# A change to a kernel

A Trainium2 kernel in Tile for eight cores. Each change is traced through the code before it is run; then its result is given, and at the end why.

## The inputs

From the reference program:

~~~python
kernel_name = 'mk_macaron_d1_jaxref_r8_08ded8'
~~~

The reference program's inputs, by name, type and shape, before any split over the cores:

~~~text
L0_attn_x: bfloat16 [8, 512, 256]
L0_attn_w_q: bfloat16 [256, 2048]
L0_attn_w_kv: bfloat16 [256, 1024]
L0_attn_w_dense: bfloat16 [2048, 256]
L0_ffn_sim_matrix: bfloat16 [256, 16]
L0_ffn_gates: bfloat16 [16]
L0_ffn_q_proj: bfloat16 [16, 256, 128]
L0_ffn_k_proj: bfloat16 [16, 256, 128]
L0_ffn_v_proj: bfloat16 [16, 256, 128]
L0_ffn_o_proj: bfloat16 [16, 128, 256]
~~~

## The kernel

This version passes the check below. Parts that the changes do not touch are left out, as marked.

~~~python
from concourse import mybir, bass
from concourse.libnrt import PhysicalAddress, get_dma_mask_from_physical, logical_to_physical_core_id
F32 = mybir.dt.float32
BF = mybir.dt.bfloat16
FP16 = mybir.dt.float16
FR = mybir.dt.float32r
A = mybir.ActivationFunctionType
OP = mybir.AluOpType
AX = mybir.AxisListType
P = 128
T = 4
C = 256
E = 16
H = 128
S = 512
GROUPS = 4
HPG = 4
HEADS = 16
EPS = 1e-5
SCALE = 128.0 ** -0.5
NEG = -1.0e30
NX = 6
LN2 = 0.6931471805599453
def input_shard_spec():
    return {"L0_attn_x": (("core_a", "core_b", "hbm"), None, None)}
def kernel(tc, ins, outs):
# ... lines 27 to 29 left out
    with tc.sbuf_pool(name="const", bufs=1) as cp, tc.sbuf_pool(name="work", bufs=1) as wp, tc.sbuf_pool(name="rot", bufs=2) as rp, tc.psum_pool(name="ps", bufs=1) as pp, tc.tile_pool(name="dr", bufs=1, space=bass.MemoryType.DRAM) as dp:
        TAGS = {"U": 2, "B": 2, "C": 2, "D": 2}
        def ps(shape=(P, 512), dt=F32, name="ps", tag="C"):
            return pp.tile(list(shape), dt, name=name, tag=tag, bufs=TAGS[tag])
        x0 = cp.tile([P, T, C], BF, name="x0")
        nc.sync.dma_start(out=x0[:], in_=x_in[0].rearrange("(t p) c -> p t c", p=P))
        sim = cp.tile([P, 2, E], BF, name="sim")
        nc.scalar.dma_start(out=sim[:], in_=ins["L0_ffn_sim_matrix"][:, :].rearrange("(p t) e -> p t e", t=2))
        gat = cp.tile([P, E], BF, name="gat")
        nc.scalar.dma_start(out=gat[:], in_=ins["L0_ffn_gates"][:].partition_broadcast(P))
        W = cp.tile([P, 3, E, 2, H], BF, name="W", tag="sh")
# ... lines 41 to 44 left out
        O = cp.tile([P, E, C], BF, name="O")
        nc.sync.dma_start(out=O[:], in_=ins["L0_ffn_o_proj"][:, :, :].rearrange("e h c -> h e c"))
        Wq = cp.tile([P, 2, HEADS * H], BF, name="Wq")
        nc.sync.dma_start(out=Wq[:], in_=ins["L0_attn_w_q"][:, :].rearrange("(p t) e -> p t e", t=2))
        Wkv = cp.tile([P, 2, 2 * GROUPS * H], BF, name="Wkv")
        nc.sync.dma_start(out=Wkv[:], in_=ins["L0_attn_w_kv"][:, :].rearrange("(p t) e -> p t e", t=2))
        Wd = cp.tile([P, HEADS, C], BF, name="Wd")
        nc.sync.dma_start(out=Wd[:], in_=ins["L0_attn_w_dense"][:, :].rearrange("(h d) c -> d h c", d=P))
        nc.scalar.preload_act_table_set("natural_log_exp_and_others")
        idf = cp.tile([P, P], F32, name="idf")
        nc.gpsimd.memset(idf[:], 0.0)
        nc.gpsimd.affine_select(idf[:], idf[:], pattern=[[1, P]], compare_op=OP.not_equal, fill=1.0, base=0, channel_multiplier=-1)
        idb = cp.tile([P, P], BF, name="idb")
        nc.gpsimd.tensor_copy(idb[:], idf[:])
        idh = cp.tile([P, P], FP16, name="idh")
        nc.gpsimd.tensor_copy(idh[:], idf[:])
        maskn = cp.tile([P, P], BF, name="maskn")
        nc.gpsimd.memset(maskn[:], 0.0)
        nc.gpsimd.affine_select(maskn[:], maskn[:], pattern=[[-1, P]], compare_op=OP.is_ge, fill=NEG, base=0, channel_multiplier=1)
        ones = cp.tile([P, P], F32, name="ones")
        nc.gpsimd.memset(ones[:], 1.0)
        oneb = cp.tile([P, 1], BF, name="oneb")
        nc.gpsimd.memset(oneb[:], 1.0)
        b10 = cp.tile([P, 1], F32, name="b10")
        nc.gpsimd.memset(b10[:], 10.0 * LN2)
        epsb = cp.tile([P, 1], F32, name="epsb")
        nc.gpsimd.memset(epsb[:], EPS)
        sel = cp.tile([E, 6, P], FP16, name="sel")
        nc.gpsimd.memset(sel[:], 0.0)
        nc.gpsimd.affine_select(sel[:], sel[:], pattern=[[-1, 6], [0, P]], compare_op=OP.not_equal, fill=1.0, base=0, channel_multiplier=1)
        def bc_t(ap, n):
            return ap.unsqueeze(1).to_broadcast([P, n, E])
        def bc_e(ap, n):
            return ap.unsqueeze(2).to_broadcast([P, n, E])
        def ln_moments(src, nm, tiles):
            n = len(tiles)
            mv = wp.tile([P, n, 2], F32, name=f"mv_{nm}")
            for k, i in enumerate(tiles):
                st = rp.tile([P, 6], F32, name=f"st_{nm}", tag="bnst", bufs=4)
                nc.vector.bn_stats(st[:], src[:, i, :])
                nc.vector.bn_aggr(mv[:, k, :], st[:])
            return mv
        def ln_scales(mv, nm, n):
            vv = wp.tile([P, 2, n], F32, name=f"vv_{nm}")
            nc.vector.tensor_scalar(vv[:, 0, :], mv[:, :, 1], EPS, None, OP.add)
            rv = wp.tile([P, n], F32, name=f"rv_{nm}")
            nc.vector.reciprocal(rv[:], vv[:, 0, :])
            nc.vector.scalar_tensor_tensor(rv[:], mv[:, :, 1], float(C), rv[:], OP.mult, OP.mult)
            nc.vector.tensor_scalar(vv[:, 1, :], rv[:], 1e-24, float(2.0 ** 50), OP.max, OP.mult)
            ee = wp.tile([P, 2, n], F32, name=f"ee_{nm}")
            nc.scalar.activation(ee[:], vv[:], A.Ln)
            nc.scalar.activation(ee[:], ee[:], A.Exp, scale=-0.5)
            return ee
        def route_steps(raw, mv, ee, nm, first, n):
            r2 = wp.tile([P, n, E], F32, name=f"r2_{nm}")
            if first:
                for i in range(n):
                    nc.vector.scalar_tensor_tensor(r2[:, i, :], simst[:, 1, :], mv[:, i, 0:1], raw[:, i, :], OP.mult, OP.subtract)
                nc.vector.tensor_tensor(r2[:], r2[:], bc_t(isim[:], n), OP.mult)
            else:
                nc.vector.scalar_tensor_tensor(r2[:], raw, -1.0, bc_t(isim[:], n), OP.mult, OP.mult)
            if nm == "a0":
                finish_sig()
            f = wp.tile([P, n], F32, name=f"f_{nm}")
            if first:
                nc.vector.scalar_tensor_tensor(f[:], ee[:, 1, :], -float(2.0 ** 25), ee[:, 0, :], OP.mult, OP.mult)
            else:
                nc.vector.tensor_scalar(f[:], ee[:, 1, :], -float(2.0 ** 25), None, OP.mult)
            L = wp.tile([P, n, E], F32, name=f"L_{nm}")
            for i in range(n):
                nc.vector.scalar_tensor_tensor(L[:, i, :], r2[:, i, :], f[:, i:i + 1], sig[:], OP.mult, OP.subtract)
            top = wp.tile([P, n, 8], F32, name=f"top_{nm}")
            for i in range(n):
                nc.vector.max(top[:, i, :], L[:, i, :])
            mp = wp.tile([P, n], F32, name=f"mp_{nm}")
            nc.vector.tensor_scalar(mp[:], top[:, :, 0], 0.0, None, OP.max)
            G = wp.tile([P, n, E], F32, name=f"G_{nm}")
            nc.vector.scalar_tensor_tensor(G[:], L[:], 0.0, bc_e(mp[:], n), OP.max, OP.subtract)
            w = wp.tile([P, n, E], F32, name=f"w_{nm}")
            nc.scalar.activation(w[:], G[:], A.Exp)
            yield
            ina = wp.tile([P, n], F32, name=f"ina_{nm}")
            nc.vector.tensor_scalar(ina[:], top[:, :, 0], 0.0, None, OP.is_le)
            fb = wp.tile([P, n, E], F32, name=f"fb_{nm}")
            nc.vector.memset(top[:, :, 2:8], 3.0e38)
            for i in range(n):
                nc.vector.match_replace(fb[:, i, :], in_to_replace=top[:, i, :], in_values=L[:, i, :], imm_value=1.0e38)
            nc.vector.scalar_tensor_tensor(fb[:], fb[:], 1.0e38, bc_e(ina[:], n), OP.is_equal, OP.mult)
            nc.vector.scalar_tensor_tensor(w[:], L[:], 0.0, w[:], OP.is_gt, OP.mult)
            nc.vector.tensor_tensor(w[:], w[:], fb[:], OP.max)
            rs = wp.tile([P, n], F32, name=f"rs_{nm}")
            nc.vector.tensor_reduce(rs[:], w[:], axis=AX.X, op=OP.add)
            nc.vector.reciprocal(rs[:], rs[:])
            yield w, rs
        x0T = wp.tile([P, 2, S], BF, name="x0T")
        raw1 = [None, None]
        def x0_turn(p, tag):
            pt = ps((P, 2, 2, P), BF, name="x0T_ps", tag=tag)
            for u in range(2):
                for t in range(2):
                    nc.tensor.transpose(pt[:, t, u, :], x0[:, 2 * p + u, t::2], idb[:])
            return pt
        def x0_copy(p, pt):
            nc.scalar.copy(x0T[:, :, p * 256:(p + 1) * 256], pt[:].rearrange("p t u k -> p t (u k)"))
        def x0_raw(p, tag):
            raw1[p] = r = ps((P, 2, E), F32, name="raw1", tag=tag)
            for u in range(2):
                i = 2 * p + u
                for t in range(2):
                    nc.tensor.matmul(r[:, u, :], lhsT=x0T[:, t, i * P:(i + 1) * P], rhs=sim[:, t, :], start=(t == 0), stop=(t == 1))
        ET = mybir.EngineType
        ms = tc.manual_schedule(engines={ET.PE, ET.Activation, ET.DVE})
        ms.__enter__()
        simf = cp.tile([P, 2, 2, E], F32, name="simf")
        nc.vector.tensor_tensor(simf[:, :, 0, :], sim[:], sim[:], OP.mult)
        nc.vector.tensor_copy(simf[:, :, 1, :], sim[:])
        pt0 = x0_turn(0, "C")
# ... lines 162 to 166 left out
        pt1 = x0_turn(1, "D")
        mv0 = ln_moments(x0, "a0", (0, 1))
        simst = cp.tile([P, 2, E], F32, name="simst")
        nc.vector.tensor_scalar(simst[:, 0, :], cs_ps[:, 0:E], 1e-24, None, OP.max)
        nc.vector.tensor_copy(simst[:, 1, :], cs_ps[:, E:2 * E])
        isim = cp.tile([P, E], F32, name="isim")
        nc.scalar.activation(isim[:], simst[:, 0, :], A.Ln, scale=float(2.0 ** 20))
        nc.scalar.activation(isim[:], isim[:], A.Exp, scale=-0.5, bias=b10[:])
        sig = cp.tile([P, E], F32, name="sig")
        def scales0():
            ee = ln_scales(mv0, "a0", 2)
            nc.vector.tensor_scalar(sig[:], gat[:], -1.0, 80.0, OP.mult, OP.min)
            nc.scalar.activation(sig[:], sig[:], A.Exp)
            nc.scalar.copy(x0T[:, :, 256:512], pt1[:].rearrange("p t u k -> p t (u k)"))
            return ee
        def finish_sig():
            nc.vector.tensor_scalar(sig[:], sig[:], 1.0, None, OP.add)
            nc.vector.reciprocal(sig[:], sig[:])
        st1 = [(mv0, scales0()), None]
        wr1 = wp.tile([P, T, E], F32, name="wr1")
        wm1 = wp.tile([P, T, E], F32, name="wm1")
        wh1 = wp.tile([P, T, E], F32, name="wh1")
        def route1(p):
            mv, ee = st1[p]
            steps = route_steps(raw1[p][:], mv, ee, f"a{p}", True, 2)
            next(steps)
            yield
            w1, rs = next(steps)
            sl = slice(2 * p, 2 * p + 2)
            for u in range(2):
                nc.vector.tensor_scalar(wr1[:, 2 * p + u], w1[:, u], rs[:, u:u + 1], ee[:, 0, u:u + 1], OP.mult, OP.mult)
            yield
            nc.vector.scalar_tensor_tensor(wm1[:, sl], wr1[:, sl], -1.0, bc_e(mv[:, :, 0], 2), OP.mult, OP.mult)
            nc.vector.scalar_tensor_tensor(wh1[:, sl], w1[:], 0.5, bc_e(rs[:], 2), OP.mult, OP.mult)
        ra = route1(0)
        next(ra)
        next(ra)
        csw_ps = ps(name="csw_ps")
        def csw_in(e4):
            for e in range(4 * e4, 4 * e4 + 4):
                for j in range(3):
                    for t in range(2):
                        nc.tensor.matmul(csw_ps[:, j * E + e:j * E + e + 1], lhsT=W[:, j, e, t, :], rhs=oneb[:], start=(t == 0), stop=(t == 1))
        f1 = wp.tile([P, 4096], F32, name="f1")
        acc = f1[:, 0:1536].rearrange("p (t c) -> p t c", t=T)
        accP = f1[:, 1536:3072].rearrange("p (t c) -> p t c", t=T)
        x1P = f1[:, 3072:4096].rearrange("p (t c) -> p t c", t=T)
        pool_first = [True] * T
        def qkv_unit(i, e, first):
            pt = ps((P, 3, H), F32, name="P_ps", tag="UBD"[e % 3] if i < 2 else "UB"[e % 2])
            for t in range(2):
                nc.tensor.matmul(pt[:], lhsT=x0T[:, t, i * P:(i + 1) * P], rhs=W[:, :, e, t, :], start=(t == 0), stop=(t == 1))
            pf = pt[:].rearrange("p j h -> p (j h)")
            ws = wr1[:, i, e:e + 1]
            if e % 3 == 1 or (e in (6, 15) and i == 0) or (e in (9, 15) and i == 1):
                if pool_first[i]:
                    nc.scalar.activation(accP[:, i, :], pf, A.Copy, scale=ws)
                    pool_first[i] = False
                else:
                    tmp = rp.tile([P, 3 * H], F32, name="tmpP", tag="tmpP", bufs=4)
                    nc.scalar.activation(tmp[:], pf, A.Copy, scale=ws)
                    nc.gpsimd.tensor_tensor(accP[:, i, :], accP[:, i, :], tmp[:], OP.add)
            elif first:
                nc.scalar.activation(acc[:, i, :], pf, A.Copy, scale=ws)
            else:
                nc.vector.scalar_tensor_tensor(acc[:, i, :], pf, ws, acc[:, i, :], OP.mult, OP.add)
        qT1 = wp.tile([P, S], F32, name="qT1")
        kT1 = wp.tile([P, S], F32, name="kT1")
        def mean_corr(i):
            cp_ = ps((P, 3 * H), F32, name="corr_ps", tag="CD"[i % 2])
            nc.tensor.matmul(cp_[:], lhsT=wmT[:, i * P:(i + 1) * P], rhs=cswT[:], start=True, stop=True)
            return cp_
        def mean_first(p):
            for i in (2 * p, 2 * p + 1):
                nc.scalar.copy(accP[:, i, :], mean_corr(i)[:])
                pool_first[i] = False
        def qkv_finish(i):
            if i < 2:
                nc.vector.tensor_tensor(acc[:, i, :], mean_corr(i)[:], acc[:, i, :], OP.add)
            nc.vector.tensor_tensor(acc[:, i, :], accP[:, i, :], acc[:, i, :], OP.add)
            tp = ps((P, 2, P), F32, name="qkT_ps", tag="CD"[i % 2])
            for j in range(2):
                nc.tensor.transpose(tp[:, j, :], acc[:, i, j * H:(j + 1) * H], idf[:])
            nc.scalar.copy(qT1[:, i * P:(i + 1) * P], tp[:, 0, :])
            nc.scalar.copy(kT1[:, i * P:(i + 1) * P], tp[:, 1, :])
        def softmax_rows(sc, L, pdst, nm, norm=True):
            mx = rp.tile([P, 1], F32, name=f"smx_{nm}", tag="smx", bufs=8)
            nc.vector.tensor_reduce(mx[:], sc[:, 0:L], axis=AX.X, op=OP.max)
            nc.vector.tensor_scalar(mx[:], mx[:], -SCALE, None, OP.mult)
            sm = rp.tile([P, 1], F32, name=f"ssm_{nm}", tag="ssm", bufs=8)
            nc.scalar.activation(pdst, sc[:, 0:L], A.Exp, bias=mx[:], scale=SCALE, accum_out=sm[:])
            nc.vector.reciprocal(sm[:], sm[:])
            if norm:
                nc.vector.tensor_scalar(pdst, pdst, sm[:], None, OP.mult)
            return sm
        aoTh = wp.tile([P, S], BF, name="aoTh")
        aoTl = wp.tile([P, S], BF, name="aoTl")
        def ffn1_attn(i):
            L = (i + 1) * P
            sc = ps(name="sc1", tag="CD"[i % 2])
            if i:
                nc.tensor.matmul(sc[:, 0:i * P], lhsT=qT1[:, i * P:(i + 1) * P], rhs=kT1[:, 0:i * P], start=True, stop=True)
            nc.tensor.matmul(sc[:, i * P:L], lhsT=qT1[:, i * P:(i + 1) * P], rhs=kT1[:, i * P:L], start=True, stop=False)
            nc.tensor.matmul(sc[:, i * P:L], lhsT=idb[:], rhs=maskn[:], start=False, stop=True)
            pr = rp.tile([P, S], F32, name="pr1", tag="pr1", bufs=2)
            rs = softmax_rows(sc, L, pr[:, 0:L], "f1", norm=False)
            nc.vector.tensor_scalar(wh1[:, i, :], wh1[:, i, :], rs[:], None, OP.mult)
            ptp = ps((P, T, P), F32, name="PT1_ps", tag="CD"[i % 2])
            for j in range(i + 1):
                nc.tensor.transpose(ptp[:, j, :], pr[:, j * P:(j + 1) * P], idf[:])
            pts = rp.tile([P, T, P], F32, name="PT1", tag="PT1", bufs=2)
            nc.scalar.copy(pts[:, 0:i + 1, :], ptp[:, 0:i + 1, :])
            ao = ps((P, P), F32, name="ao1", tag="CD"[i % 2])
            for j in range(i + 1):
                nc.tensor.matmul(ao[:], lhsT=acc[:, j, 2 * H:3 * H], rhs=pts[:, j, :], start=(j == 0), stop=(j == i))
            nc.scalar.copy(aoTh[:, i * P:(i + 1) * P], ao[:])
            nc.vector.tensor_tensor(aoTl[:, i * P:(i + 1) * P], ao[:], aoTh[:, i * P:(i + 1) * P], OP.subtract)
        x1 = wp.tile([P, T, C], F32, name="x1")
        def ffn1_o(i):
            firstP = True
            first = True
            for e2 in range(E // 2):
                pt = ps((P, 2, C), F32, name="o1_ps", tag="UC"[e2 % 2] if i >= 2 else "UB"[e2 % 2])
                rhs = O[:, 2 * e2:2 * e2 + 2, :]
                nc.tensor.matmul(pt[:], lhsT=aoTh[:, i * P:(i + 1) * P], rhs=rhs, start=True, stop=False)
                nc.tensor.matmul(pt[:], lhsT=aoTl[:, i * P:(i + 1) * P], rhs=rhs, start=False, stop=True)
                for u in range(2):
                    e = 2 * e2 + u
                    ws = wh1[:, i, e:e + 1]
                    if e2 in (1, 3, 5):
                        if firstP:
                            nc.scalar.activation(x1P[:, i, :], pt[:, u, :], A.Copy, scale=ws)
                            firstP = False
                        else:
                            tmp = rp.tile([P, C], F32, name="tmpO", tag="tmpP", bufs=4)
                            nc.scalar.activation(tmp[:], pt[:, u, :], A.Copy, scale=ws)
                            nc.gpsimd.tensor_tensor(x1P[:, i, :], x1P[:, i, :], tmp[:], OP.add)
                    elif first:
                        nc.vector.scalar_tensor_tensor(x1[:, i, :], pt[:, u, :], ws, x0[:, i, :], OP.mult, OP.add)
                        first = False
                    else:
                        nc.vector.scalar_tensor_tensor(x1[:, i, :], pt[:, u, :], ws, x1[:, i, :], OP.mult, OP.add)
                yield
            nc.vector.tensor_tensor(x1[:, i, :], x1[:, i, :], x1P[:, i, :], OP.add)
        def g_qkv(p):
            for e in range(E):
                for i in (2 * p, 2 * p + 1):
                    qkv_unit(i, e, e == 0)
                    yield
        def g_chain(p):
            if p == 0:
                wm_in(p)
            for i in (2 * p, 2 * p + 1):
                qkv_finish(i)
                yield
            for i in (2 * p, 2 * p + 1):
                ffn1_attn(i)
                yield
        def g_o(p):
            for i in (2 * p, 2 * p + 1):
                yield from ffn1_o(i)
        def run(*gens):
            lists = [(g, n) for g, n in gens]
            total = max(n for _, n in lists)
            done = [0] * len(lists)
            for k in range(total):
                for q, (g, n) in enumerate(lists):
                    while done[q] * total < (k + 1) * n:
                        done[q] += 1
                        next(g, None)
            for g, _ in lists:
                for _ in g:
                    pass
        def seq(*gens):
            for g in gens:
                yield from g
        q0 = g_qkv(0)
        def units(n):
            for _ in range(n):
                next(q0)
        units(6)
        csw_in(0)
        x0_raw(1, "C")
        ms.__exit__(None, None, None)
        tc.no_sync_barrier()
        with tc.manual_schedule(engines={ET.PE}):
            units(2)
            mv1 = ln_moments(x0, "a1", (2, 3))
            st1[1] = (mv1, ln_scales(mv1, "a1", 2))
            units(4)
            rb = route1(1)
            next(rb)
            csw_in(1)
            units(2)
            next(rb)
            units(6)
            for r in (ra, rb):
                next(r, None)
            csw_in(2)
            units(12)
            csw_in(3)
        wmT = wp.tile([E, S], FR, name="wmT")
        csw = wp.tile([P, 3 * E], F32, name="csw")
        nc.scalar.copy(csw[:], csw_ps[:, 0:3 * E])
        cswT_ps = ps((E, 3 * H), F32, name="cswT_ps")
        for j in range(3):
            nc.tensor.transpose(cswT_ps[:, j * H:(j + 1) * H], csw[:, j * E:(j + 1) * E], idf[:])
        cswT = wp.tile([E, 3 * H], FR, name="cswT")
        nc.scalar.copy(cswT[:], cswT_ps[:])
        def wm_in(p):
            wmT_ps = ps((E, 2, P), F32, name="wmT_ps")
            for u in range(2):
                nc.tensor.transpose(wmT_ps[:, u, :], wm1[:, 2 * p + u, :], idf[:])
            nc.scalar.copy(wmT[:, p * 256:(p + 1) * 256], wmT_ps[:].rearrange("p u k -> p (u k)"))
        run((g_chain(0), 4))
        wm_in(1)
        mean_first(1)
        run((g_qkv(1), 32))
        xnT = wp.tile([P, 2, S], FP16, name="xnT")
        kT = wp.tile([P, GROUPS, S], FP16, name="kT")
        V = wp.tile([P, T, GROUPS, H + 1], FP16, name="V")
        nc.gpsimd.memset(V[:, :, :, H:H + 1], 1.0)
        ctxT = wp.tile([P, 2, HEADS, 256], FP16, name="ctxT")
        x2 = wp.tile([P, T, C], F32, name="x2")
        rsall = wp.tile([P, T, HEADS], F32, name="rsall")
        def attn_in(p, tag):
            tl = (2 * p, 2 * p + 1)
            mv2 = wp.tile([P, 2, 2], F32, name=f"mv_b{p}")
            rstd = wp.tile([P, 2], F32, name=f"rstd_b{p}")
            for u, i in enumerate(tl):
                st = rp.tile([P, 6], F32, name=f"st_b{p}", tag="bnst", bufs=4)
                nc.vector.bn_stats(st[:], x1[:, i, :])
                nc.vector.bn_aggr(mv2[:, u, :], st[:])
            nc.scalar.activation(rstd[:], mv2[:, :, 1], A.Ln, bias=epsb[:])
            nc.scalar.activation(rstd[:], rstd[:], A.Exp, scale=-0.5)
            pt = ps((P, 2, 2, P), FP16, name="xnT_ps", tag=tag)
            for u, i in enumerate(tl):
                xn = rp.tile([P, C], FP16, name="xn2", tag="xn2", bufs=2)
                nc.vector.tensor_scalar(xn[:], x1[:, i, :], mv2[:, u, 0:1], rstd[:, u:u + 1], OP.subtract, OP.mult)
                for t in range(2):
                    nc.tensor.transpose(pt[:, t, u, :], xn[:, t::2], idh[:])
            sl = slice(p * 256, (p + 1) * 256)
            nc.scalar.copy(xnT[:, :, sl], pt[:].rearrange("p t u k -> p t (u k)"))
            for g2 in range(GROUPS // 2):
                pt = ps((P, 2, 256), F32, name="k_ps", tag=tag)
                for u in range(2):
                    g = 2 * g2 + u
                    for t in range(2):
                        nc.tensor.matmul(pt[:, u, :], lhsT=Wkv[:, t, g * H:(g + 1) * H], rhs=xnT[:, t, sl], start=(t == 0), stop=(t == 1))
                nc.scalar.copy(kT[:, 2 * g2:2 * g2 + 2, sl], pt[:])
                yield
            for i in tl:
                pt = ps((P, GROUPS, H), F32, name="v_ps", tag=tag)
                for t in range(2):
                    nc.tensor.matmul(pt[:], lhsT=xnT[:, t, i * P:(i + 1) * P], rhs=Wkv[:, t, GROUPS * H:2 * GROUPS * H], start=(t == 0), stop=(t == 1))
                nc.vector.tensor_copy(V[:, i, :, 0:H], pt[:])
        class Heads:
            def __init__(self, p, h0):
                self.p, self.h0, self.g = p, h0, h0 // HPG
                self.sl = slice(p * 256, (p + 1) * 256)
            def q(self):
                qp = ps((P, 2, 256), F32, name="q_ps", tag="D")
                for u in range(2):
                    h = self.h0 + u
                    for t in range(2):
                        nc.tensor.matmul(qp[:, u, :], lhsT=Wq[:, t, h * H:(h + 1) * H], rhs=xnT[:, t, self.sl], start=(t == 0), stop=(t == 1))
                self.qh = rp.tile([P, 2, 256], FP16, name="qh", tag="qh", bufs=3)
                (nc.vector.tensor_copy if self.p else nc.scalar.copy)(self.qh[:], qp[:])
            def scores(self):
                nj = 2 * self.p + 2
                self.PT = PT = rp.tile([P, 4, 2, 256], FP16, name="PT", tag="PT", bufs=3)
                for j in range(nj):
                    sc = ps((P, 2, 256), F32, name="sc", tag="B")
                    q0 = 0 if j < nj - 1 else P
                    for u in range(2):
                        nc.tensor.matmul(sc[:, u, q0:], lhsT=kT[:, self.g, j * P:(j + 1) * P], rhs=self.qh[:, u, q0:], start=True, stop=True)
                    nc.scalar.activation(PT[:, j, :, q0:], sc[:, :, q0:], A.Exp, scale=SCALE)
                    if j >= nj - 2:
                        nc.gpsimd.affine_select(PT[:, j, :, q0:q0 + P], PT[:, j, :, q0:q0 + P], pattern=[[0, 2], [1, P]], compare_op=OP.is_ge, fill=0.0, base=0, channel_multiplier=-1)
            def av(self):
                h0 = self.h0
                self.ctx = rp.tile([P, 2, 2, H], FP16, name="ctx", tag="ctx", bufs=4)
                for u2 in range(2):
                    i = 2 * self.p + u2
                    av = ps((P, 2, H + 1), F32, name="av_ps", tag="C")
                    for u in range(2):
                        for j in range(i + 1):
                            nc.tensor.matmul(av[:, u, :], lhsT=self.PT[:, j, u, u2 * P:(u2 + 1) * P], rhs=V[:, j, self.g, :], start=(j == 0), stop=(j == i))
                    rs = rsall[:, i, h0:h0 + 2]
                    nc.vector.reciprocal(rs, av[:, :, H])
                    nc.vector.tensor_tensor(self.ctx[:, :, u2, :], av[:, :, 0:H], rs.unsqueeze(2).to_broadcast([P, 2, H]), OP.mult)
            def out(self):
                if self.p == 0 or self.h0 < HEADS - 4:
                    nc.sync.dma_start_transpose(out=ctxT[:, self.p, self.h0:self.h0 + 2, :].rearrange("d u (a k) -> d (u a) k", a=2), in_=self.ctx[:].rearrange("k u a d -> k (u a d)"))
                    return
                tp = ps((P, 2, 2, P), FP16, name="ctxT_ps", tag="D")
                for u2 in range(2):
                    for u in range(2):
                        nc.tensor.transpose(tp[:, u, u2, :], self.ctx[:, u, u2, :], idh[:])
                dst = ctxT[:, self.p, self.h0:self.h0 + 2, :]
                src = tp[:].rearrange("p u a k -> p u (a k)")
                nc.vector.tensor_copy(dst, src)
        def g_heads(p):
            hs = [Heads(p, h0) for h0 in range(0, HEADS, 2)]
            n = len(hs)
            for k in range(n + 3):
                if k < n:
                    hs[k].q()
                if 0 <= k - 1 < n:
                    hs[k - 1].scores()
                if 0 <= k - 2 < n:
                    hs[k - 2].av()
                if 0 <= k - 3 < n:
                    hs[k - 3].out()
                yield
        def dense_mm(i, tag="U", heads=range(HEADS), pt=None):
            if pt is None:
                pt = ps((P, C), F32, name="d_ps", tag=tag)
            for h in heads:
                nc.tensor.matmul(pt[:], lhsT=ctxT[:, i // 2, h, i % 2 * P:(i % 2 + 1) * P], rhs=Wd[:, h, :], start=(h == 0), stop=(h == HEADS - 1))
            return pt
        def dense_add(i, pt):
            nc.vector.tensor_tensor(x2[:, i, :], pt[:], x1[:, i, :], OP.add)
        def dense(i):
            dense_add(i, dense_mm(i))
        xhT = wp.tile([P, 2, S], FP16, name="xhT")
        xlT = wp.tile([P, 2, S], FP16, name="xlT")
        wT = wp.tile([E, 2, 256], FP16, name="wT")
        wbc = [wp.tile([P, E, 256], FP16, name=f"wbc{p}") for p in range(2)]
        wdr = [dp.tile([E, 256], FP16, name=f"wdr{p}") for p in range(2)]
        def ffn2_route(p):
            tl = (2 * p, 2 * p + 1)
            mv3 = ln_moments(x2, f"c{p}", tl)
            ee3 = ln_scales(mv3, f"c{p}", 2)
            raw3 = ps((P, 2, E), F32, name="raw3", tag="U")
            pts = [ps((P, 2, 2, P), FP16, name="xhT_ps", tag="U"), ps((P, 2, 2, P), FP16, name="xlT_ps", tag="U")]
            sl = slice(p * 256, (p + 1) * 256)
            for u, i in enumerate(tl):
                xf = rp.tile([P, C], F32, name="xf3", tag="xf3", bufs=2)
                nc.vector.tensor_scalar(xf[:], x2[:, i, :], mv3[:, u, 0:1], ee3[:, 0, u:u + 1], OP.subtract, OP.mult)
                xh = rp.tile([P, C], FP16, name="xh3", tag="xh3", bufs=2)
                nc.scalar.copy(xh[:], xf[:])
                xl = rp.tile([P, C], FP16, name="xl3", tag="xl3", bufs=2)
                nc.vector.tensor_tensor(xl[:], xf[:], xh[:], OP.subtract)
                for t in range(2):
                    nc.tensor.transpose(pts[0][:, t, u, :], xh[:, t::2], idh[:])
                    nc.tensor.transpose(pts[1][:, t, u, :], xl[:, t::2], idh[:])
            nc.scalar.copy(xhT[:, :, sl], pts[0][:].rearrange("p t u k -> p t (u k)"))
            nc.vector.tensor_copy(xlT[:, :, sl], pts[1][:].rearrange("p t u k -> p t (u k)"))
            for u, i in enumerate(tl):
                n = 0
                for src in (xhT, xlT):
                    for t in range(2):
                        nc.tensor.matmul(raw3[:, u, :], lhsT=src[:, t, i * P:(i + 1) * P], rhs=sim[:, t, :], start=(n == 0), stop=(n == 3))
                        n += 1
            w3, rs3 = list(route_steps(raw3[:], mv3, ee3, f"c{p}", False, 2))[-1]
            nc.vector.tensor_tensor(w3[:], w3[:], bc_e(rs3[:], 2), OP.mult)
            wT_ps = ps((E, 256), F32, name="wT_ps", tag="U")
            for u in range(2):
                nc.tensor.transpose(wT_ps[:, u * P:(u + 1) * P], w3[:, u, :], idf[:])
            nc.vector.tensor_copy(wT[:, p, :], wT_ps[:])
            e0 = 6 if p else 0
            nc.scalar.dma_start(out=wdr[p][e0:E], in_=wT[e0:E, p, :])
            for ea, eb in ((e0, 6), (6, E)):
                if ea < eb:
                    nc.scalar.dma_start(out=wbc[p][:, ea:eb], in_=wdr[p][ea:eb].partition_broadcast(P))
            for e in range(0, e0, 2):
                bp = ps((P, 2, 256), F32, name="wbc_ps", tag="U")
                for u in range(2):
                    nc.tensor.matmul(bp[:, u, :], lhsT=sel[:, e + u, :], rhs=wT[:, p, :], start=True, stop=True)
                nc.scalar.copy(wbc[p][:, e:e + 2, :], bp[:])
        qT3 = wp.tile([P, S], FR, name="qT3")
        kT3 = wp.tile([P, S], FR, name="kT3")
        V3 = wp.tile([P, T, H], FP16, name="V3")
        def x_tile(p, e):
            X = rp.tile([P, 2, 256], FP16, name="X3", tag="X3", bufs=NX)
            x_fill(X, p, e)
            return X
        def x_fill(X, p, e):
            nc.vector.tensor_tensor(X[:], xhT[:, :, p * 256:(p + 1) * 256], wbc[p][:, e, :].unsqueeze(1).to_broadcast([P, 2, 256]), OP.mult)
        def ffn2_qkv(p, pre=(), late=0):
            rest = []
            def v_mm(e, X):
                for t in range(2):
                    for u in range(2):
                        nc.tensor.matmul(vp[:, u, :], lhsT=X[:, t, u * P:(u + 1) * P], rhs=W[:, 2, e, t, :], start=e == 0 and t == 0 and u == 0, stop=e == E - 1 and t == 1, skip_group_check=True)
            sl = slice(p * 256, (p + 1) * 256)
            qk = ps((P, 2, 256), F32, name="qk3_ps", tag="D" if p == 0 else "B")
            vp = ps((P, 2, H), F32, name="v3_ps", tag="D" if p == 0 else "B")
            for e in range(E):
                X = pre[e] if e < len(pre) else x_tile(p, e)
                for t in range(2):
                    st, sp = (e == 0 and t == 0), (e == E - 1 and t == 1)
                    for j in range(2):
                        nc.tensor.matmul(qk[:, j, :], lhsT=W[:, j, e, t, :], rhs=X[:, t, :], start=st and j == 0, stop=sp, skip_group_check=True)
                if e < E - late:
                    v_mm(e, X)
                else:
                    rest.append((e, X))
                yield
            nc.scalar.copy(qT3[:, sl], qk[:, 0, :])
            nc.vector.tensor_copy(kT3[:, sl], qk[:, 1, :])
            if late:
                yield
            for e, X in rest:
                v_mm(e, X)
            nc.scalar.copy(V3[:, 2 * p:2 * p + 2, :], vp[:])
            yield
        xo = wp.tile([P, T, C], BF, name="xo")
        def ffn2_out(i):
            p, u = i // 2, i % 2
            L = (i + 1) * P
            sc = ps(name="sc3")
            if i:
                nc.tensor.matmul(sc[:, 0:i * P], lhsT=qT3[:, i * P:(i + 1) * P], rhs=kT3[:, 0:i * P], start=True, stop=True)
            nc.tensor.matmul(sc[:, i * P:L], lhsT=qT3[:, i * P:(i + 1) * P], rhs=kT3[:, i * P:L], start=True, stop=False)
            nc.tensor.matmul(sc[:, i * P:L], lhsT=idb[:], rhs=maskn[:], start=False, stop=True)
            pr = rp.tile([P, S], FP16, name="pr3", tag="pr3", bufs=2)
# ... lines 585 to 590 left out
            pts = rp.tile([P, T, P], FP16, name="PT3", tag="PT3", bufs=2)
# ... lines 592 to 596 left out
            aoT = rp.tile([P, P], FP16, name="aoT3", tag="aoT3", bufs=2)
# ... lines 598 to 600 left out
            for q4 in range(4):
                wa = rp.tile([P, 4, P], FP16, name="wa3", tag="wa3", bufs=4)
# ... lines 603 to 609 left out
        def exact_attention():
            def head(g, hh):
# ... lines 612 to 614 left out
                qh = rp.tile([P, 2, 256], FP16, name="qhx", tag="qh", bufs=3)
                qv = qh[:].rearrange("p a b -> p (a b)")
                nc.scalar.copy(qv, pt[:])
                for i in range(T):
                    L = (i + 1) * P
                    sc = ps(name="scx")
                    if i:
                        nc.tensor.matmul(sc[:, 0:i * P], lhsT=qv[:, i * P:(i + 1) * P], rhs=kT[:, bass.ds(g, 1), 0:i * P], start=True, stop=True)
                    nc.tensor.matmul(sc[:, i * P:L], lhsT=qv[:, i * P:(i + 1) * P], rhs=kT[:, bass.ds(g, 1), i * P:L], start=True, stop=False)
                    nc.tensor.matmul(sc[:, i * P:L], lhsT=idb[:], rhs=maskn[:], start=False, stop=True)
                    pr = rp.tile([P, S], FP16, name="prx", tag="pr3", bufs=2)
                    softmax_rows(sc, L, pr[:, 0:L], "x")
                    tp = ps((P, T, P), FP16, name="PTx_ps")
                    for j in range(i + 1):
                        nc.tensor.transpose(tp[:, j, :], pr[:, j * P:(j + 1) * P], idh[:])
                    pts = rp.tile([P, T, P], FP16, name="PTx", tag="PT3", bufs=2)
                    nc.scalar.copy(pts[:, 0:i + 1, :], tp[:, 0:i + 1, :])
                    ct = ps((P, P), F32, name="ctx_psx")
                    for j in range(i + 1):
                        nc.tensor.matmul(ct[:], lhsT=V[:, j, bass.ds(g, 1), 0:H], rhs=pts[:, j, :], start=(j == 0), stop=(j == i))
                    nc.vector.tensor_copy(ctxT[:, i // 2, bass.ds(g * HPG + hh, 1), i % 2 * P:(i % 2 + 1) * P], ct[:].unsqueeze(1))
            with tc.For_i(0, GROUPS) as g:
                with tc.For_i(0, HPG) as hh:
                    head(g, hh)
            with tc.For_i(0, 2) as p:
                with tc.For_i(0, 2) as u:
                    pt = ps((P, C), F32, name="dx_ps")
                    for h in range(HEADS):
                        nc.tensor.matmul(pt[:], lhsT=ctxT[:, bass.ds(p, 1), h, bass.ds(u * P, P)], rhs=Wd[:, h, :], start=(h == 0), stop=(h == HEADS - 1))
                    nc.vector.tensor_tensor(x2[:, bass.ds(2 * p + u, 1), :], pt[:].unsqueeze(1), x1[:, bass.ds(2 * p + u, 1), :], OP.add)
            ffn2_route(0)
            for e, X in enumerate(pre):
                x_fill(X, 0, e)
        a1 = wp.tile([P, T * HEADS], F32, name="rng1")
        a2 = wp.tile([P, 1], F32, name="rng2")
        fi = wp.tile([1, 1], mybir.dt.int32, name="rng")
        def range_rows():
            rv = rsall[:].rearrange("p t h -> p (t h)")
            nc.vector.tensor_scalar(a1[:], rv, 0.0, None, OP.is_gt)
            nc.vector.scalar_tensor_tensor(a1[:], rv, 256.0, a1[:], OP.is_le, OP.mult)
            nc.vector.tensor_reduce(a2[:], a1[:], axis=AX.X, op=OP.min)
        def range_count():
            fp = ps((1, 1), F32, name="rng_ps")
            nc.tensor.matmul(fp[:], lhsT=a2[:], rhs=ones[:, 0:1], start=True, stop=True)
            nc.vector.tensor_copy(fi[:], fp[:])
        def range_load():
            return nc.values_load(fi[0:1, 0:1], min_val=0, max_val=P)
        run((g_chain(1), 4))
        run((g_o(0), 16))
        a0 = attn_in(0, "B")
        g0 = g_heads(0)
        next(a0)
        next(g0)
        run((a0, 1))
        run((g_o(1), 16))
        for _ in range(5):
            next(g0)
        run((attn_in(1, "U"), 1))
        run((g0, 5))
        g1 = g_heads(1)
        next(g1)
        next(g1)
        dense(0)
        dense(1)
        ffn2_route(0)
        for _ in range(8):
            next(g1)
        with tc.block(), tc.manual_schedule(engines={ET.PE, ET.DVE}):
            early = range(HEADS - 2)
# ... lines 684 to 686 left out
            pre = [x_tile(0, e) for e in range(NX)]
            run((g1, 1))
            range_count()
            late = range(HEADS - 2, HEADS)
            dense_mm(2, "B", late, d2)
            dense_mm(3, "B", late, d3)
            good = range_load()
        with tc.If(good < P, preferred_fallthrough_block=True):
            exact_attention()
        dense_add(2, d2)
        dense_add(3, d3)
        q3 = ffn2_qkv(0, pre)
        for _ in range(NX):
            next(q3)
        ffn2_route(1)
        run((q3, 16 - NX))
        outs_ = [ffn2_out(i) for i in range(T)]
        def step(*tiles):
            for i in tiles:
                next(outs_[i], None)
                yield
        q3 = ffn2_qkv(1, late=4)
        first = step(0, 1, 0, 1, 0, 1)
        for k in range(E):
            next(q3)
            if k in (1, 3, 6, 8, 11, 13):
                next(first)
# ... lines 714 to 717 left out
        every = cp.tile([P, T, 7, C], BF, name="every", tag="sh")
# ... lines 719 to 738 left out
~~~

## The check

Each version is built for the chip and then run in the instruction-level simulator with its race detector on. The run must end, and the outputs must be finite and agree with the reference within bounds. A version can fail by a data race, a semaphore race, a deadlock, NaN or inf, wrong values, a read of memory that it has not written, or a refusal by the build. The simulator fills memory that was never written with NaN and refuses most reads of bytes that still belong to an earlier tile. Tile gives a tile its slot at its first write; tiles of one tag take their slots in the order in which the code first writes them, while other ready work may be reordered; a deadlock over slots is found when the kernel is built.

## Change 1, to the kernel above

~~~diff
--- before.py
+++ after.py
@@ -185,7 +185,7 @@
         st1 = [(mv0, scales0()), None]
         wr1 = wp.tile([P, T, E], F32, name="wr1")
         wm1 = wp.tile([P, T, E], F32, name="wm1")
-        wh1 = wp.tile([P, T, E], F32, name="wh1")
+        wn1 = wp.tile([P, T, E], F32, name="wn1")
         def route1(p):
             mv, ee = st1[p]
             steps = route_steps(raw1[p][:], mv, ee, f"a{p}", True, 2)
@@ -197,7 +197,7 @@
                 nc.vector.tensor_scalar(wr1[:, 2 * p + u], w1[:, u], rs[:, u:u + 1], ee[:, 0, u:u + 1], OP.mult, OP.mult)
             yield
             nc.vector.scalar_tensor_tensor(wm1[:, sl], wr1[:, sl], -1.0, bc_e(mv[:, :, 0], 2), OP.mult, OP.mult)
-            nc.vector.scalar_tensor_tensor(wh1[:, sl], w1[:], 0.5, bc_e(rs[:], 2), OP.mult, OP.mult)
+            nc.vector.tensor_tensor(wn1[:, sl], w1[:], bc_e(rs[:], 2), OP.mult)
         ra = route1(0)
         next(ra)
         next(ra)
@@ -207,10 +207,9 @@
                 for j in range(3):
                     for t in range(2):
                         nc.tensor.matmul(csw_ps[:, j * E + e:j * E + e + 1], lhsT=W[:, j, e, t, :], rhs=oneb[:], start=(t == 0), stop=(t == 1))
-        f1 = wp.tile([P, 4096], F32, name="f1")
+        f1 = wp.tile([P, 3072], F32, name="f1")
         acc = f1[:, 0:1536].rearrange("p (t c) -> p t c", t=T)
         accP = f1[:, 1536:3072].rearrange("p (t c) -> p t c", t=T)
-        x1P = f1[:, 3072:4096].rearrange("p (t c) -> p t c", t=T)
         pool_first = [True] * T
         def qkv_unit(i, e, first):
             pt = ps((P, 3, H), F32, name="P_ps", tag="UBD"[e % 3] if i < 2 else "UB"[e % 2])
@@ -233,7 +232,7 @@
         qT1 = wp.tile([P, S], F32, name="qT1")
         kT1 = wp.tile([P, S], F32, name="kT1")
         def mean_corr(i):
-            cp_ = ps((P, 3 * H), F32, name="corr_ps", tag="CD"[i % 2])
+            cp_ = ps((P, 3 * H), F32, name="corr_ps", tag="CD"[i] if i < 2 else "U")
             nc.tensor.matmul(cp_[:], lhsT=wmT[:, i * P:(i + 1) * P], rhs=cswT[:], start=True, stop=True)
             return cp_
         def mean_first(p):
@@ -244,7 +243,7 @@
             if i < 2:
                 nc.vector.tensor_tensor(acc[:, i, :], mean_corr(i)[:], acc[:, i, :], OP.add)
             nc.vector.tensor_tensor(acc[:, i, :], accP[:, i, :], acc[:, i, :], OP.add)
-            tp = ps((P, 2, P), F32, name="qkT_ps", tag="CD"[i % 2])
+            tp = ps((P, 2, P), F32, name="qkT_ps", tag="CD"[i] if i < 2 else "U")
             for j in range(2):
                 nc.tensor.transpose(tp[:, j, :], acc[:, i, j * H:(j + 1) * H], idf[:])
             nc.scalar.copy(qT1[:, i * P:(i + 1) * P], tp[:, 0, :])
@@ -259,55 +258,65 @@
             if norm:
                 nc.vector.tensor_scalar(pdst, pdst, sm[:], None, OP.mult)
             return sm
-        aoTh = wp.tile([P, S], BF, name="aoTh")
-        aoTl = wp.tile([P, S], BF, name="aoTl")
+        aoT1 = wp.tile([P, S], FP16, name="aoT1")
+        V1 = wp.tile([P, T, H], FP16, name="V1")
+        rs1 = wp.tile([P, T], F32, name="rs1")
         def ffn1_attn(i):
             L = (i + 1) * P
-            sc = ps(name="sc1", tag="CD"[i % 2])
+            tag = "CD"[i] if i < 2 else "U"
+            nc.vector.tensor_copy(V1[:, i, :], acc[:, i, 2 * H:3 * H])
+            sc = ps(name="sc1", tag=tag)
             if i:
                 nc.tensor.matmul(sc[:, 0:i * P], lhsT=qT1[:, i * P:(i + 1) * P], rhs=kT1[:, 0:i * P], start=True, stop=True)
             nc.tensor.matmul(sc[:, i * P:L], lhsT=qT1[:, i * P:(i + 1) * P], rhs=kT1[:, i * P:L], start=True, stop=False)
             nc.tensor.matmul(sc[:, i * P:L], lhsT=idb[:], rhs=maskn[:], start=False, stop=True)
-            pr = rp.tile([P, S], F32, name="pr1", tag="pr1", bufs=2)
+            pr = rp.tile([P, S], FP16, name="pr1", tag="pr1", bufs=2)
             rs = softmax_rows(sc, L, pr[:, 0:L], "f1", norm=False)
-            nc.vector.tensor_scalar(wh1[:, i, :], wh1[:, i, :], rs[:], None, OP.mult)
-            ptp = ps((P, T, P), F32, name="PT1_ps", tag="CD"[i % 2])
+            nc.vector.tensor_scalar(rs1[:, i:i + 1], rs[:], 0.5, None, OP.mult)
+            ptp = ps((P, T, P), FP16, name="PT1_ps", tag=tag)
             for j in range(i + 1):
-                nc.tensor.transpose(ptp[:, j, :], pr[:, j * P:(j + 1) * P], idf[:])
-            pts = rp.tile([P, T, P], F32, name="PT1", tag="PT1", bufs=2)
+                nc.tensor.transpose(ptp[:, j, :], pr[:, j * P:(j + 1) * P], idh[:])
+            pts = rp.tile([P, T, P], FP16, name="PT1", tag="PT1", bufs=2)
             nc.scalar.copy(pts[:, 0:i + 1, :], ptp[:, 0:i + 1, :])
-            ao = ps((P, P), F32, name="ao1", tag="CD"[i % 2])
+            ao = ps((P, P), F32, name="ao1", tag=tag)
             for j in range(i + 1):
-                nc.tensor.matmul(ao[:], lhsT=acc[:, j, 2 * H:3 * H], rhs=pts[:, j, :], start=(j == 0), stop=(j == i))
-            nc.scalar.copy(aoTh[:, i * P:(i + 1) * P], ao[:])
-            nc.vector.tensor_tensor(aoTl[:, i * P:(i + 1) * P], ao[:], aoTh[:, i * P:(i + 1) * P], OP.subtract)
+                nc.tensor.matmul(ao[:], lhsT=V1[:, j, :], rhs=pts[:, j, :], start=(j == 0), stop=(j == i))
+            nc.scalar.copy(aoT1[:, i * P:(i + 1) * P], ao[:])
         x1 = wp.tile([P, T, C], F32, name="x1")
+        wT = wp.tile([E, 4, 256], FP16, name="wT")
+        wdr = [dp.tile([E, 256], FP16, name=f"wdr{k}") for k in range(4)]
+        def spread(k, wsrc, tag, e0, eng):
+            if k not in spreads:
+                spreads[k] = wp.tile([P, E, 256], FP16, name=f"wbc{k}", tag=f"wbc{k % 2}")
+            bc = spreads[k]
+            wT_ps = ps((E, 256), F32, name="wT_ps", tag=tag)
+            for u in range(2):
+                nc.tensor.transpose(wT_ps[:, u * P:(u + 1) * P], wsrc[:, u, :], idf[:])
+            (nc.vector.tensor_copy if k >= 2 else nc.scalar.copy)(wT[:, k, :], wT_ps[:])
+            eng.dma_start(out=wdr[k][e0:E], in_=wT[e0:E, k, :])
+            for ea, eb in ((e0, 6), (6, E)):
+                if ea < eb:
+                    eng.dma_start(out=bc[:, ea:eb], in_=wdr[k][ea:eb].partition_broadcast(P))
+            for e in range(0, e0, 2):
+                bp = ps((P, 2, 256), F32, name="wbc_ps", tag=tag)
+                for u in range(2):
+                    nc.tensor.matmul(bp[:, u, :], lhsT=sel[:, e + u, :], rhs=wT[:, k, :], start=True, stop=True)
+                nc.scalar.copy(bc[:, e:e + 2, :], bp[:])
+            return bc
+        spreads = {}
+        wbc1 = [None, None]
         def ffn1_o(i):
-            firstP = True
-            first = True
-            for e2 in range(E // 2):
-                pt = ps((P, 2, C), F32, name="o1_ps", tag="UC"[e2 % 2] if i >= 2 else "UB"[e2 % 2])
-                rhs = O[:, 2 * e2:2 * e2 + 2, :]
-                nc.tensor.matmul(pt[:], lhsT=aoTh[:, i * P:(i + 1) * P], rhs=rhs, start=True, stop=False)
-                nc.tensor.matmul(pt[:], lhsT=aoTl[:, i * P:(i + 1) * P], rhs=rhs, start=False, stop=True)
-                for u in range(2):
-                    e = 2 * e2 + u
-                    ws = wh1[:, i, e:e + 1]
-                    if e2 in (1, 3, 5):
-                        if firstP:
-                            nc.scalar.activation(x1P[:, i, :], pt[:, u, :], A.Copy, scale=ws)
-                            firstP = False
-                        else:
-                            tmp = rp.tile([P, C], F32, name="tmpO", tag="tmpP", bufs=4)
-                            nc.scalar.activation(tmp[:], pt[:, u, :], A.Copy, scale=ws)
-                            nc.gpsimd.tensor_tensor(x1P[:, i, :], x1P[:, i, :], tmp[:], OP.add)
-                    elif first:
-                        nc.vector.scalar_tensor_tensor(x1[:, i, :], pt[:, u, :], ws, x0[:, i, :], OP.mult, OP.add)
-                        first = False
-                    else:
-                        nc.vector.scalar_tensor_tensor(x1[:, i, :], pt[:, u, :], ws, x1[:, i, :], OP.mult, OP.add)
-                yield
-            nc.vector.tensor_tensor(x1[:, i, :], x1[:, i, :], x1P[:, i, :], OP.add)
+            op_ = ps((P, C), F32, name="o1_ps", tag="B" if i < 2 else "U")
+            for q4 in range(4):
+                wa = rp.tile([P, 4, P], FP16, name="wa1", tag="wa3", bufs=4)
+                nc.vector.tensor_tensor(wa[:], aoT1[:, i * P:(i + 1) * P].unsqueeze(1).to_broadcast([P, 4, P]), wbc1[i // 2][:, 4 * q4:4 * q4 + 4, i % 2 * P:(i % 2 + 1) * P], OP.mult)
+                for k in range(4):
+                    e = 4 * q4 + k
+                    nc.tensor.matmul(op_[:], lhsT=wa[:, k, :], rhs=O[:, e, :], start=(e == 0), stop=(e == E - 1))
+                if q4 < 3:
+                    yield
+            nc.vector.scalar_tensor_tensor(x1[:, i, :], op_[:], rs1[:, i:i + 1], x0[:, i, :], OP.mult, OP.add)
+            yield
         def g_qkv(p):
             for e in range(E):
                 for i in (2 * p, 2 * p + 1):
@@ -325,7 +334,7 @@
         def g_o(p):
             for i in (2 * p, 2 * p + 1):
                 yield from ffn1_o(i)
-        def run(*gens):
+        def run(*gens, drain=True):
             lists = [(g, n) for g, n in gens]
             total = max(n for _, n in lists)
             done = [0] * len(lists)
@@ -334,7 +343,7 @@
                     while done[q] * total < (k + 1) * n:
                         done[q] += 1
                         next(g, None)
-            for g, _ in lists:
+            for g, _ in lists if drain else ():
                 for _ in g:
                     pass
         def seq(*gens):
@@ -378,8 +387,10 @@
             for u in range(2):
                 nc.tensor.transpose(wmT_ps[:, u, :], wm1[:, 2 * p + u, :], idf[:])
             nc.scalar.copy(wmT[:, p * 256:(p + 1) * 256], wmT_ps[:].rearrange("p u k -> p (u k)"))
+        wbc1[0] = spread(0, wn1[:, 0:2], "C", 0, nc.sync)
         run((g_chain(0), 4))
         wm_in(1)
+        wbc1[1] = spread(1, wn1[:, 2:4], "C", 0, nc.sync)
         mean_first(1)
         run((g_qkv(1), 32))
         xnT = wp.tile([P, 2, S], FP16, name="xnT")
@@ -491,9 +502,7 @@
             dense_add(i, dense_mm(i))
         xhT = wp.tile([P, 2, S], FP16, name="xhT")
         xlT = wp.tile([P, 2, S], FP16, name="xlT")
-        wT = wp.tile([E, 2, 256], FP16, name="wT")
-        wbc = [wp.tile([P, E, 256], FP16, name=f"wbc{p}") for p in range(2)]
-        wdr = [dp.tile([E, 256], FP16, name=f"wdr{p}") for p in range(2)]
+        wbc = [None, None]
         def ffn2_route(p):
             tl = (2 * p, 2 * p + 1)
             mv3 = ln_moments(x2, f"c{p}", tl)
@@ -521,20 +530,7 @@
                         n += 1
             w3, rs3 = list(route_steps(raw3[:], mv3, ee3, f"c{p}", False, 2))[-1]
             nc.vector.tensor_tensor(w3[:], w3[:], bc_e(rs3[:], 2), OP.mult)
-            wT_ps = ps((E, 256), F32, name="wT_ps", tag="U")
-            for u in range(2):
-                nc.tensor.transpose(wT_ps[:, u * P:(u + 1) * P], w3[:, u, :], idf[:])
-            nc.vector.tensor_copy(wT[:, p, :], wT_ps[:])
-            e0 = 6 if p else 0
-            nc.scalar.dma_start(out=wdr[p][e0:E], in_=wT[e0:E, p, :])
-            for ea, eb in ((e0, 6), (6, E)):
-                if ea < eb:
-                    nc.scalar.dma_start(out=wbc[p][:, ea:eb], in_=wdr[p][ea:eb].partition_broadcast(P))
-            for e in range(0, e0, 2):
-                bp = ps((P, 2, 256), F32, name="wbc_ps", tag="U")
-                for u in range(2):
-                    nc.tensor.matmul(bp[:, u, :], lhsT=sel[:, e + u, :], rhs=wT[:, p, :], start=True, stop=True)
-                nc.scalar.copy(wbc[p][:, e:e + 2, :], bp[:])
+            wbc[p] = spread(2 + p, w3, "U", 6 if p else 0, nc.scalar)
         qT3 = wp.tile([P, S], FR, name="qT3")
         kT3 = wp.tile([P, S], FR, name="kT3")
         V3 = wp.tile([P, T, H], FP16, name="V3")
@@ -659,15 +655,17 @@
             nc.vector.tensor_copy(fi[:], fp[:])
         def range_load():
             return nc.values_load(fi[0:1, 0:1], min_val=0, max_val=P)
-        run((g_chain(1), 4))
-        run((g_o(0), 16))
+        c1 = g_chain(1)
+        next(c1)
+        next(c1)
+        run((g_o(0), 8), (c1, 1), drain=False)
         a0 = attn_in(0, "B")
+        next(a0)
+        next(c1)
+        run((a0, 2))
+        run((g_o(1), 8))
         g0 = g_heads(0)
-        next(a0)
-        next(g0)
-        run((a0, 1))
-        run((g_o(1), 16))
-        for _ in range(5):
+        for _ in range(6):
             next(g0)
         run((attn_in(1, "U"), 1))
         run((g0, 5))
~~~

### Trace

1. Inventory.
 - `wh1` becomes `wn1` ([P,T,E] F32), written with `tensor_tensor` and without the 0.5.
 - `f1` shrinks to 3072 columns and `x1P` is gone.
 - `mean_corr`, `qkv_finish` and `ffn1_attn` take PSUM tag C or D for i<2 and U for i>=2.
 - `aoTh`/`aoTl` become `aoT1` (FP16). `V1` and `rs1` are new. `pr1`, `PT1_ps` and `PT1` become FP16.
 - `spread` is new. `wT` has four planes, there are four `wdr`, and `wbc{k}` sits under tags `wbc0`/`wbc1`.
 - `ffn1_o` becomes one 16-matmul accumulation with `wa1` under tag `wa3`.
 - `run` gains `drain`. `spread(0)` and `spread(1)` are called around `g_chain(0)`, and `ffn2_route` calls `spread(2+p)`.
 - The driver order of `c1`, `g_o`, `a0` and `g0` changes.

2. Who writes `wn1` before `spread` reads it? `route1(0)` is advanced by `next(ra)` twice, which reaches its second `yield`. The third advance is `for r in (ra, rb): next(r, None)`, and it runs the `wm1` and `wn1` lines. `rb` likewise gets `next(rb)`, `next(rb)` and the loop. Both halves of `wn1`, slices 0:2 and 2:4, are written before `wbc1[0] = spread(0, ...)`. The operands `w1` [P,2,E] and `bc_e(rs[:], 2)` [P,2,E] are F32 in SBUF and match in shape.

3. `spread(0, wn1[:, 0:2], "C", 0, nc.sync)`, by hand.
 - `wT_ps` is (E,256) F32, 1 KiB per partition, so it fits one bank.
 - u=0 transposes [128,16] into columns 0:128 and u=1 into 128:256, F32 with `idf`.
 - ACT copies to `wT[:, 0, :]` as FP16, then `wdr[0][0:16]` is written from `wT[0:16, 0, :]`.
 - With e0=0 both pairs (0,6) and (6,16) are loaded, so all 16 rows of `bc` are written. `range(0, 0, 2)` is empty.
 - Could the read of `wdr[0]` overtake the write? The Trainium skill's DMA page says two DMAs on one queue are not ordered and a dependent one must wait on the completion semaphore. `wdr` is a tile of pool `dp`, so the read depends on the write through tracked accesses and the wait is generated.

4. Slots of `wbc`. k=0 and k=2 share tag `wbc0`, and k=1 and k=3 share `wbc1`, with bufs=1. Can k=2 be written while k=0 is still needed?
 - Readers of k=0 are `ffn1_o(0)` and `ffn1_o(1)` through `wbc1[i // 2]`, all issued inside `run((g_o(0), 8), ...)`.
 - The first write of k=2 is in `ffn2_route(0)`, after `dense(1)`.
 - Readers of k=1 finish in `run((g_o(1), 8))`, and k=3 is first written in `ffn2_route(1)`.
 - Every reader precedes the successor's first write in the code, so each release waits only on older work.

5. The repeat in `exact_attention`: `ffn2_route(0)` calls `spread(2, ...)` again under the `If`. Would that ask for a new slot? `if k not in spreads` is false the second time, so the same tile is rewritten and `wbc[0]` remains that object. `x_fill` then reads it. No fresh slot of `wbc0` is wanted inside the branch. The middle of `head` is left out and nothing is concluded from it.

6. Generator counts. `ffn1_o` yields for q4=0,1,2 and once after the `x1` line: four per tile, eight for `g_o(p)`.
 - `run((g_o(0), 8), (c1, 1), drain=False)` has total=8. At k=0 `g_o` does q4=0 of tile 0, then `c1`: 0*8 < 1, so one advance. At k=1, 8 < 2 is false. At k=4 tile 1 does q4=0; at k=7 tile 1 reaches its last yield, after `x1[:, 1, :]` is written.
 - `c1` had two advances, `qkv_finish(2)` and `qkv_finish(3)`. This one is `ffn1_attn(2)`; the later `next(c1)` is `ffn1_attn(3)`.
 - `drain=False` therefore abandons no work. The `x1` line runs before its yield, which is what that depended on.

7. `attn_in(0, "B")` has two yields. `next(a0)` reaches the first, and `run((a0, 2))` reaches the second and then the `V` copies at the end. `g_heads(0)` starts afterwards with six advances. It needs `xnT[0:256]`, `kT` j=0,1 and `V` 0,1, all written by then. `run((g0, 5))` completes its 11 trips.

8. PSUM slots: can an open accumulation starve a tag?
 - `op_` for tiles 0 and 1 takes B. Between its q4 steps the code issues only `ffn1_attn(2)`, on U. The next B tiles, from `attn_in(0)`, come after both `op_` tiles.
 - For tiles 2 and 3 `op_` takes U, after `ffn1_attn(3)` has used U for `sc1`, `PT1_ps` and `ao1`, each evacuated before the next is needed.
 - `mean_first(1)` puts two correction tiles in U and copies each out on ACT before `g_qkv(1)` writes U.
 - On C, `csw_ps`, `cswT_ps`, `wT_ps` and `wmT_ps` are short-lived and their readers follow at once.
 No cycle appears. Zero regions: `op_` is alone in its bank with `start=(e == 0)`, `stop=(e == E - 1)`, one group.

9. Operand legality.
 - `PT1_ps` FP16 receives transposes of FP16 `pr` with `idh`; output dtype equals input dtype, and runs of 128 elements are even and aligned, as the skill's PSUM page wants.
 - `pr1` tile 0 writes columns 0:128 only, and j=0 is all that is read; `pts[:, 0:i + 1, :]` limits the copy.
 - `ao` multiplies FP16 `V1` with FP16 `pts`.
 - `op_` mixes FP16 `wa` with BF `O`; mixing these is already seen in printed lines, where `X` FP16 meets `W` BF.
 - The `wa` multiply takes two SBUF inputs that both start at partition 0, so the quadrant hazard does not arise.

10. First writes: `V1[:, i, :]` is written at the top of `ffn1_attn(i)` and read for j<=i. The order is 0, 1, 2, 3, so every j exists. `aoT1` tile i is written by `ffn1_attn(i)`: 0 and 1 in `g_chain(0)`, 2 and 3 before `g_o(1)`. `rs1[:, i:i+1]` likewise.

11. Algebra. Formerly x1 = x0 + sum_e (0.5·w·rs_route·rs_soft)·(ao·O_e). Now `wa[d, e, q]` = ao[d,q]·wn[q,e]; the matmul gives [q,c] summed over d and e; the final line multiplies by `rs1` = 0.5·rs_soft and adds `x0`. Query columns `i % 2 * P` of the 256-wide spread match `u*P` in the transposes. The factors agree.

12. Precision. `V1`, `pr`, `aoT1`, the weights and `wa` are rounded to FP16, about 5e-4 relative each, where F32 and a high/low BF pair stood. Overflow? `pr` is at most 1 and rows have at most 512 terms, so `ao` stays far below 65504 for ordinary V. Could the rounding flip the gate `L > 0` of FFN2? It perturbs `x1`, but the later attention already carries FP16 `qh`, `kT`, `PT` and `ctx` into `x2`, so noise of that size was present. A flip near zero is possible, not shown.

13. Space. `f1` loses 4 KiB, `pr1` and `PT1` lose 2 KiB each, `aoTh`/`aoTl` to `aoT1` loses 1 KiB; `V1` adds 1 KiB and `wT` 1 KiB. The sum falls. Some of `ffn2_out` is left out.

14. Weighing. No ordering, slot or shape fault was found. The riskiest new access is the shared `wbc0` slot, closed by the last `wbc1[i // 2]` read in `g_o(0)` preceding `ffn2_route(0)`. The remaining doubt is numerical, from FP16 in FFN1 feeding a hard gate. The forecast is that the version passes.

Verdict before the run: it passes the check (chance of passing: 80 in 100).

### Result

The version passed the check.

## Why change 1 passed

A near version failed with a data race:

~~~text
concourse.bass_interp.WorkerRaceCondition: Worker process crashed during simulation: 1 (exit code 1), 2 (exit code 1), 3 (exit code 1), 4 (exit code 1), 5 (exit code 1), 6 (exit code 1), 7 (exit code 1), 8 (exit code 1)
Worker 1 raised bass_rust.RaceCondition: Single-core race (core 0)
READ(wbc2_2161) without proper synchronization with prior op WRITE(wbc2_1485) that updates DMAHW1_88 to 96, but this READ only waited on DMAHW1_88 >= 80. The prior op is SDMA packets on HWDGE queue of Activation (qActDynamicHW) engines 0,1,2,3,4,5,6,7,8,9,10,11,12,13,14,15 (#4 on engine 0).
[cut]
~~~

From that version to this one:

~~~diff
--- before.py
+++ after.py
@@ -287,5 +287,7 @@
         wdr = [dp.tile([E, 256], FP16, name=f"wdr{k}") for k in range(4)]
         def spread(k, wsrc, tag, e0, eng):
-            bc = wp.tile([P, E, 256], FP16, name=f"wbc{k}", tag=f"wbc{k % 2}")
+            if k not in spreads:
+                spreads[k] = wp.tile([P, E, 256], FP16, name=f"wbc{k}", tag=f"wbc{k % 2}")
+            bc = spreads[k]
             wT_ps = ps((E, 256), F32, name="wT_ps", tag=tag)
             for u in range(2):
@@ -302,4 +304,5 @@
                 nc.scalar.copy(bc[:, e:e + 2, :], bp[:])
             return bc
+        spreads = {}
         wbc1 = [None, None]
         def ffn1_o(i):
~~~

The change could most easily have broken at the second `ffn2_route(0)`, inside `exact_attention()` under `tc.If(good < P, ...)`. It calls `spread(2, ...)` again and reassigns `wbc[0]`. The arm is traced whether or not it is taken at run time. After it, `ffn2_qkv(0, pre)` reads `wbc[0]` through `x_tile` for e = 6 to 15, rows that `bc[:, ea:eb]` loads with (6, E).

In the near version the second call made another tile named `wbc2` in the one slot of `wbc0`. The message shows both: READ of `wbc2_2161`, prior WRITE of `wbc2_1485` on the Activation queue. The read waited for 80 where the write ends at 96, one DMA increment of 16 short. Likely the arm was skipped, so those reads met the outer load with no wait on it; the message does not name the instructions.

`if k not in spreads` and `bc = spreads[k]` keep one tile, so readers after the join also depend on the outer loads. In the earlier kernel `wbc` was a list of tiles made once, outside `ffn2_route`.

The deciding rule is in the code and message: a tile that is written both before an arm and inside it, and read after it, must be one tile object. The skill's DMA page adds that only the full increment shows that the data landed. The taken arm: not run, as far as is shown.

On a chip. No chip run of this version is shown, and a pass in the simulator leaves that open.

The trace in hindsight. The forecast was right. Step 5 decided it: `if k not in spreads` is false the second time, "so the same tile is rewritten". It gave only the slot as the reason and did not trace the skipped arm, where the post-join reads must wait for the outer DMA; step 14 then ranked another access as riskiest.

Step 8 is false in "are short-lived and their readers follow at once": `csw_ps` is first written in `csw_in(0)` and read only after `csw_in(3)`, with 2+4+2+6+12 = 26 units between, holding a C slot throughout.

The pass settles the FP16 doubt of step 12 for the test's inputs. Step 12's remark on noise already present was a guess. Steps 5 and 13 set the left-out lines aside; step 5 calls those of `head` its middle, but they stand directly after `def head(g, hh):`, so they are its first lines.

To carry over. When tile creation moves into a helper that is called both before a conditional arm and inside it, check that both calls write the same tile object if code after the join reads it, and trace the path that skips the arm.
